# A change to a kernel

A Trainium2 kernel in raw Bass. Each change is traced through the code before it is run; then its result is given, and at the end why.

## The inputs

The reference program's inputs, by name, type and shape:

~~~text
x: float32 [2, 256, 512]
ctx_4096: float32 [2, 512, 512]
L0_attn_Wq: float32 [512, 4096]
L0_attn_bq: float32 [4096]
L0_attn_Wk: float32 [512, 4096]
L0_attn_bk: float32 [4096]
L0_attn_Wv: float32 [512, 4096]
L0_attn_bv: float32 [4096]
L0_attn_Wo: float32 [4096, 512]
L0_attn_bo: float32 [512]
L0_attn_gq: float32 [4096]
L0_attn_gk: float32 [4096]
L0_xattn_x1_scale: float32 [1]
L0_xattn_x1_zp: float32 [1]
L0_xattn_x2_scale: float32 [1]
L0_xattn_x2_zp: float32 [1]
L0_ffn_base_W: float32 [512, 512]
L0_ffn_base_b: float32 [512]
L0_ffn_router_W: float32 [15, 512]
L0_ffn_router_b: float32 [15]
L0_ffn_A: float32 [8, 16, 512]
L0_ffn_B: float32 [8, 512, 16]
L0_ffn_expert_map: int32 [15]
~~~

## The kernel

This version passes the check below. Parts that the changes do not touch are left out, as marked.

~~~python
from contextlib import ExitStack
import concourse.bass as bass
from concourse import mybir
F32 = mybir.dt.float32
F32R = mybir.dt.float32r
BF16 = mybir.dt.bfloat16
I32 = mybir.dt.int32
ALU = mybir.AluOpType
ACT = mybir.ActivationFunctionType
AX = mybir.AxisListType
P = 128
B, S, D = 2, 256, 512
T = B * S
NT = T // P
NC = D // P
SKV = 512
NH, DH = 32, 128
NP = NH // 2
NS = 2 * NH
PW = 2 * DH
INNER = NH * DH
NE, RK, NR = 8, 16, 15
RA = P + NR + 1
EPS_LN, EPS_RMS = 1e-5, 1e-6
ROUND = 12582912.0
WARM_UP = 10
MID = 128.0
QMIN, QMAX = 0.0, 255.0
assert QMIN == 0.0
U1 = 2 * NH
def decoder_layer(nc, x, ctx_t, wk, wq, wv, wo, bk, bq, bv, bo, gk, gq, qscal, ra_w, base_b, router_b, bm_w,
                  expert_map, out):
    st = ExitStack()
    with st:
        def sem(name):
            return st.enter_context(nc.semaphore(name))
        def bank(name, shape, dt=F32):
            return st.enter_context(nc.psum_tensor(name, shape, dt))
        base = (nc.sbuf_base + 63) // 64 * 64
        top = [base]
        def place(name, shape, dt, at=None):
            size = {F32: 4, F32R: 4, BF16: 2, I32: 4}[dt]
            for n in shape[1:]:
                size *= n
            if at is None:
                at = top[0]
                top[0] += (size + 31) // 32 * 32
            return nc.alloc_sbuf_tensor_at(name, shape, dt, offset=at), at
        def here(name, shape, dt, at=None):
            return place(name, shape, dt, at)[0]
# ... lines 51 to 100 left out
        KS = T * 4
# ... lines 102 to 107 left out
        ctx_kept = nc.dram_tensor("ctx_kept", (P, B * NC, SKV), BF16, kind="Internal").ap()
# ... lines 109 to 111 left out
        bb_b = here("bb_b", [P, D], F32, k_at + 14 * KS)
        wo_30_hi = here("wo_30_hi", [P, D], F32R, k_at + 5 * KS)
        wo_30_lo = here("wo_30_lo", [P, D], F32R, k_at + 6 * KS)
        k_31_hi = here("k_31_hi", [P, T], F32R, k_at + 7 * KS)
        k_31_lo = here("k_31_lo", [P, T], F32R, k_at + 8 * KS)
# ... lines 117 to 174 left out
        w_hi_done = sem("w_hi_done")
        w_lo_dve = sem("w_lo_dve")
        w_lo_pool = sem("w_lo_pool")
        proj_ready = sem("proj_ready")
        squared = sem("squared")
# ... lines 180 to 203 left out
        v_hi_done = sem("v_hi_done")
        v_lo_done = sem("v_lo_done")
        wo_used = sem("wo_used")
        qs_landed = sem("qs_landed")
# ... lines 208 to 261 left out
        def last_halves():
            return [p_flat[NT - 1][:, 0:PW], acc[1][:, 0:PW]]
        def out_parts():
            whole = [(t, slice(0, D), p_flat[t]) for t in range(NT - 1)]
            return whole + [(NT - 1, slice(g * PW, (g + 1) * PW), half) for g, half in enumerate(last_halves())]
        def peeled(n, first, end):
            return isinstance(n, int) and first <= n < end
        def head(a, h):
            return a[:, bass.ds(h, 1), :].rearrange("p a t -> p (a t)")
        def column(a, h):
            return a[:, bass.ds(h, 1)]
        def parts(n):
            return [w[:, n, 0:NC * DH].rearrange("p (c n) -> p c n", c=NC) for w in (w_hi, w_lo)]
        def pair_parts(n):
            return [w[:, n, :].rearrange("p (c n) -> p c n", c=NC) for w in (w_hi, w_lo)]
        block = st.enter_context(nc.Block())
        @block.sync
        def _(sp):
# ... lines 280 to 282 left out
                sp.dma_start(raw[:, r, :], wk[r]).then_inc(w_landed[r], 16)
            for dst, src in ((bk_c, bk), (bq_c, bq), (bv_c, bv), (g_c, gk), (gq_c, gq)):
                sp.dma_start(dst[:], src).then_inc(const_landed, 16)
            def load_heads(w, i, before):
                for r in range(4):
                    sp.wait_ge(w_lo_dve, before + 4 * i + r - 3)
                    sp.dma_start(raw[:, r, :], w[bass.ds(4 * i + r, 1)].rearrange("a p n -> (a p) n")
                                 ).then_inc(w_landed[r], 16)
            sp.dma_start(qs_b[:], qscal.partition_broadcast(P)).then_inc(qs_landed, 16)
            for i in range(1, NH // 4):
                load_heads(wk, i, 0)
                if i <= NT:
                    g = slice(2 * (i - 1), 2 * i)
                    sp.dma_start(ctx_f[:, g, :], ctx_t[:, g, :]).then_inc(ctx_landed[i - 1], 16)
                if i == NT:
                    sp.dma_start(bo_b[:], bo.partition_broadcast(P)).then_inc(x_bo_landed, 16)
                    for t in range(NT):
                        sp.dma_start(xb[:, t, :], x[t]).then_inc(x_bo_landed, 16)
            sp.wait_ge(ctx_quantised, B * NC // 2)
            sp.dma_start(ctx_kept, ctx_k[:]).then_inc(ctx_kept_out, 16)
            with sp.Fori(0, NH // 4) as i:
                load_heads(wq, i, NH)
            def load_wv(pair, c, n):
                sp.dma_start(raw[:, n, :], wv[bass.ds(2 * pair + c, 1)].rearrange("a p n -> (a p) n")
                             ).then_inc(w_landed[n], 16)
            def load_wo(h):
                sp.dma_start(raw[:, 1, :], wo[bass.ds(h, 1)].rearrange("a p n -> (a p) n")
                             ).then_inc(w_landed[1], 16)
            for n in range(4):
                sp.wait_ge(w_lo_dve, U1 - 3 + n if n < 2 else U1 + n - 1)
                load_wv(n // 2, n % 2, n % 2)
            def pair_loads(p):
                for j in range(3 if peeled(p, NP - 1, NP) else 4):
                    if peeled(p, 0, 1) and j < 2:
                        sp.wait_ge(w_lo_dve, U1 + 3 + j)
                    else:
                        sp.wait_ge(w_lo_pool, 4 * p + j - 1)
                    if j % 2:
                        load_wo(2 * p + j // 2)
                    else:
                        load_wv(p + 2, j // 2, 0)
            pair_loads(0)
            with sp.Fori(1, 8) as p:
                pair_loads(p)
            pair_loads(8)
            pair_loads(9)
            sp.wait_ge(scores_ready, 2 * 18)
            pair_loads(10)
            sp.dma_start(wo_last_f[:], wo[NH - 1]).then_inc(wo_last_landed, 16)
            sp.dma_start(ra_f[:], ra_w).then_inc(ra_landed, 16)
            sp.dma_start(bm_f[:], bm_w).then_inc(bm_landed, 16)
            sp.dma_start(bb_b[:], base_b.partition_broadcast(P)).then_inc(base_b_landed, 16)
            sp.dma_start(rb_b[:], router_b.partition_broadcast(P)).then_inc(router_b_landed, 16)
            sp.dma_start(em_i[:], expert_map.partition_broadcast(P)).then_inc(map_landed, 16)
            pair_loads(11)
            sp.wait_ge(scores_ready, 2 * 22)
            sp.wait_ge(ctx_kept_out, 16)
            sp.dma_start(ctx_q[:], ctx_kept).then_inc(ctx_back, 16)
            for p in range(12, NP - 1):
                pair_loads(p)
            pair_loads(NP - 1)
            for n, (t, cols, y) in enumerate(out_parts()):
                sp.wait_ge(out_done, n + 1)
                sp.dma_start(out[t][:, cols], xn[:, t, cols]).then_inc(stored, 16)
            sp.wait_ge(stored, 16 * (NT + 1))
        def column_sums(pe, b):
            if b == 0:
                pe.wait_ge(ctx_back, 16)
                pe.wait_ge(ones_b_made, 1)
            for c in range(NC):
                mm = pe.matmul(p_flat[b], ones_b[:], ctx_q[:, b * NC + c, :], start=(c == 0), stop=(c == NC - 1))
            mm.then_inc(col_sums_ready, 1)
        def add_column_part(pe, t):
            if t % 2 == 0:
                pe.wait_ge(col_lo_done, t // 2 + 1)
            pe.wait_ge(linear_done, t + 1)
            pe.matmul(acc[t][:], ident_r[:], corr_hi[:, t // 2, :], start=False, stop=False, skip_group_check=True)
            pe.matmul(acc[t][:], ident_r[:], corr_lo[:, t // 2, :], start=False, stop=True, skip_group_check=True
                      ).then_inc(col_part_added, 1)
        def transpose_q1(pe, t):
            pe.wait_ge(q1_done, t + 1)
            if t >= 2:
                pe.wait_ge(q1t_out, t - 1)
            for c in range(NC):
                mm = pe.transpose(p_flat[2 + t % 2][:, c * P:(c + 1) * P], xn[:, t, c * P:(c + 1) * P], ident[:])
            mm.then_inc(q1t_ready, 1)
        def quant_product(pe, t):
            pe.wait_ge(q1t_out, t + 1)
            if t >= 2:
                pe.wait_ge(x2_done, t - 1)
            elif t == 1:
                pe.wait_ge(col_lo_done, 2)
            for c in range(NC):
                mm = pe.matmul(p_flat[t % 2], q1t[:, t, c, :], ctx_q[:, t // 2 * NC + c, :], start=(c == 0),
                               stop=(c == NC - 1))
            mm.then_inc(product_ready, 1)
        def row_sums(pe):
            for t in range(NT):
                for c in range(NC):
                    mm = pe.matmul(p_flat[3][:, t:t + 1], q1t[:, t, c, :], ones_b[:, 0:1],
                                   start=(c == 0), stop=(c == NC - 1))
            mm.then_inc(row_sums_ready, 1)
        def transpose_x3(pe, t):
            pe.wait_ge(x3_normed, t + 1)
            for c in range(NC):
                mm = pe.transpose(acc[t][:, c * P:(c + 1) * P], xn[:, t, c * P:(c + 1) * P], ident[:])
            mm.then_inc(x3t_ready, 1)
        def low_rank(pe, t):
# ... lines 391 to 401 left out
            mm.then_inc(low_rank_ready, 1)
        def base_out(pe, t, chunks=range(NC)):
            tt = slice(t * P, (t + 1) * P)
            if t == 0 and chunks[0] == 0:
                pe.wait_ge(w_lo_pool, NS - 1)
            if t < 2:
                pe.wait_ge(x2_done, 3 + t)
            elif t == 3:
                pe.wait_ge(row_part_done, 1)
            if t < NT - 1:
# ... lines 412 to 414 left out
            for dst, g in groups:
                for c in chunks:
                    hi, lo = [w[:, g, c * PW:(c + 1) * PW] for w in (w_hi, w_lo)]
                    pe.matmul(dst, xnt_hi[:, c, tt], hi, start=(c == 0), stop=False, skip_group_check=True)
# ... lines 419 to 421 left out
        def _(pe):
# ... lines 423 to 430 left out
            def first_unit():
# ... lines 432 to 434 left out
                for g in range(2):
                    pe.wait_ge(xt_hi, 1 + 2 * g)
                    tk = slice(g * S, (g + 1) * S)
                    for c in range(NC):
                        pe.matmul(p_flat[2][:, tk], hi[:, c, :], xnt_hi[:, c, tk], start=(g == 0 and c == 0), stop=False,
                                  skip_group_check=True)
                    if g == 0:
# ... lines 442 to 450 left out
            def project(i, r, before):
                u = before + 4 * i + r
                n = r % 2
                pe.wait_ge(w_lo_dve, u + 1)
                if not peeled(u, 0, 2):
                    pe.wait_ge(squared, u - 1)
                hi, lo = parts(n)
                for c in range(NC):
                    pe.matmul(p_flat[2 + n], hi[:, c, :], xnt_hi[:, c, :], start=(c == 0), stop=False)
                    pe.matmul(p_flat[2 + n], lo[:, c, :], xnt_hi[:, c, :], start=False, stop=False)
                    mm = pe.matmul(p_flat[2 + n], hi[:, c, :], xnt_lo[:, c, :], start=False, stop=(c == NC - 1))
                mm.then_inc(proj_ready, 1)
            def sum_squares(sums, dst, n):
                pe.wait_ge(summed, n)
                for t in range(NT):
                    mm = pe.matmul(dst[:, t:t + 1], sums[:, t * P:(t + 1) * P], ones[:, 0:1],
                                   start=True, stop=True)
                mm.then_inc(ssq_ready, 1)
# ... lines 469 to 481 left out
            project(0, 0, NH)
            project(0, 1, NH)
            sum_squares(acc_k, p_flat[0], NH)
            project(0, 2, NH)
            project(0, 3, NH)
            pe.wait_ge(diag_made, NT)
            pe.matmul(p_flat[1], ones[:], diag[:].rearrange("p t n -> p (t n)"), start=True, stop=True
                      ).then_inc(rkb_ready, 1)
            with pe.Fori(1, NH // 4) as i:
                for r in range(4):
                    project(i, r, NH)
            def scores(h, b, s=None):
                kh, kl, qh, ql = k_hi, k_lo, q_hi, q_lo
                if s is None:
                    s = 2 * h + b
                    if b == 0:
                        pe.wait_ge(kq_lo, 2 * h + 2)
                elif h == NH - 1:
                    kh, kl, qh, ql = k_31_hi, k_31_lo, q_31_hi, q_31_lo
                    pe.wait_ge(kq_31_lo, 2)
                if not peeled(s, 0, 1):
                    pe.wait_ge(exp_done, 2 * s)
                kb = slice(b * S, (b + 1) * S)
                for a in range(2):
                    qa = slice(b * S + a * P, b * S + (a + 1) * P)
                    pe.matmul(p_s[:, a, :], qh[:, qa], kh[:, kb], start=True, stop=False)
                    pe.matmul(p_s[:, a, :], ql[:, qa], kh[:, kb], start=False, stop=False)
                    mm = pe.matmul(p_s[:, a, :], qh[:, qa], kl[:, kb], start=False, stop=True)
                mm.then_inc(scores_ready, 1)
            def transpose_probs(s, b):
                pe.wait_ge(p_normed, s + 1)
                for m in range(2):
                    for a in range(2):
                        mm = pe.transpose(p_t[:, m, a * P:(a + 1) * P],
                                          probs[:, b, a, m * P:(m + 1) * P], ident[:])
                mm.then_inc(pt_ready, 1)
            def v_tile(pair, t, par, by, split):
                if t == 0:
                    pe.wait_ge(by, split)
                e = 2 * pair + t // 2
                if t % 2 == 0 and not peeled(e, 0, 1):
                    pe.wait_ge(v_lo_done, e)
                hi, lo = pair_parts(par)
                tt = slice(t * P, (t + 1) * P)
                for c in range(NC):
                    pe.matmul(p_v[:, t % 2, :], xnt_hi[:, c, tt], hi[:, c, :], start=(c == 0), stop=False)
                    pe.matmul(p_v[:, t % 2, :], xnt_hi[:, c, tt], lo[:, c, :], start=False, stop=False)
                    mm = pe.matmul(p_v[:, t % 2, :], xnt_lo[:, c, tt], hi[:, c, :], start=False,
                                   stop=(c == NC - 1))
                if t % 2:
                    mm.then_inc(v_ready, 1)
            def project_out(h, b):
                if b == 0:
                    pe.wait_ge(o_lo_done, h + 1)
                    pe.wait_ge(w_lo_pool, 2 * h + 2)
                for t in (2 * b, 2 * b + 1):
                    tt = slice(t * P, (t + 1) * P)
                    pe.matmul(acc[t][:], o_hi[:, tt], wo_hi[:], start=False, stop=False, skip_group_check=True)
                    pe.matmul(acc[t][:], o_lo[:, tt], wo_hi[:], start=False, stop=False, skip_group_check=True)
                    mm = pe.matmul(acc[t][:], o_hi[:, tt], wo_lo[:], start=False, stop=False,
                                   skip_group_check=True)
                if b == 1:
                    mm.then_inc(wo_used, 1)
            def project_last(n):
                w, b = n % 2, n // 2
                pe.wait_ge(o_lo_done, NH - 1 + n)
                if w == 0:
                    pe.wait_ge(w_lo_pool, NS - 2)
                else:
                    pe.wait_ge(wo_last_done, 1)
                oh, ol, wh, wl = ((o_hi, o_lo, wo_30_hi, wo_30_lo), (o_last_hi, o_last_lo, wo_last_hi, wo_last_lo))[w]
                for t in (2 * b, 2 * b + 1):
                    tt = slice(t * P, (t + 1) * P)
                    pe.matmul(acc[t][:], oh[:, tt], wh[:], start=False, stop=False, skip_group_check=True)
                    pe.matmul(acc[t][:], ol[:, tt], wh[:], start=False, stop=False, skip_group_check=True)
                    mm = pe.matmul(acc[t][:], oh[:, tt], wl[:], start=False, stop=(w == 1), skip_group_check=True)
                    if w == 1:
                        mm.then_inc(x1_ready, 1)
            def probs_v(s, within, b, par, half):
                pe.wait_ge(pt_lo_done, s + 1)
                for m in range(2):
                    cols = slice(within * DH, (within + 1) * DH)
                    vh, vl = v_hi[:, par, 2 * b + m, cols], v_lo[:, par, 2 * b + m, cols]
                    dst = p_o[:, half * S:(half + 1) * S]
                    pe.matmul(dst, vh, pt_hi[:, m, :], start=(m == 0), stop=False)
                    pe.matmul(dst, vl, pt_hi[:, m, :], start=False, stop=False)
                    mm = pe.matmul(dst, vh, pt_lo[:, m, :], start=False, stop=(m == 1))
                mm.then_inc(pv_done, 1)
            def pair(p, par, first=False):
                for j in range(4):
                    b = j % 2
                    h = 2 * p + j // 2
                    s = 2 * h + b
                    scores(h + b, 1 - b)
                    transpose_probs(s, b)
                    if first:
                        v_tile(p + 1, j, 1 - par, w_lo_dve, U1 + 4)
                    else:
                        v_tile(p + 1, j, 1 - par, w_lo_pool, 4 * p - 1)
                    if not (first and j < 2):
                        project_out(h - 1, b)
                    if j == 0:
                        pe.wait_ge(v_lo_done, 2 * p + 2)
                    probs_v(s, j // 2, b, par, b)
            def last_pair():
                for j in range(4):
                    s = NS - 4 + j
                    if j < 3:
                        scores(NH - 2 + (j + 1) % 2, (j + 1) // 2, s + 1)
                    transpose_probs(s, j % 2)
                    if j < 2:
                        project_out(NH - 3, j)
                    if j > 0:
                        project_last(j - 1)
                    if j == 0:
                        pe.wait_ge(v_lo_done, NH)
                    if j == 2:
                        column_sums(pe, 0)
                    probs_v(s, j % 2, j // 2, 1, j % 2)
                column_sums(pe, 1)
                project_last(3)
            v_tile(0, 0, 0, w_lo_dve, U1 + 2)
            v_tile(0, 1, 0, w_lo_dve, U1 + 2)
            sum_squares(acc_q, p_flat[2], U1)
            scores(0, 0)
            v_tile(0, 2, 0, w_lo_dve, U1 + 2)
            v_tile(0, 3, 0, w_lo_dve, U1 + 2)
            pe.wait_ge(ssq_out, 2)
            pair(0, 0, first=True)
            with pe.Fori(0, (NP - 6) // 2) as i:
                pair(2 * i + 1, 1)
                pair(2 * i + 2, 0)
            for p in range(NP - 5, NP - 1):
                pair(p, p % 2)
            last_pair()
            transpose_q1(pe, 0)
            add_column_part(pe, 0)
            add_column_part(pe, 1)
            quant_product(pe, 0)
            transpose_q1(pe, 1)
            quant_product(pe, 1)
            add_column_part(pe, 2)
            transpose_q1(pe, 2)
            add_column_part(pe, 3)
            transpose_q1(pe, 3)
            quant_product(pe, 2)
            transpose_x3(pe, 0)
            quant_product(pe, 3)
            row_sums(pe)
            transpose_x3(pe, 1)
            low_rank(pe, 0)
            base_out(pe, 0, range(0, 2))
            transpose_x3(pe, 2)
            base_out(pe, 0, range(2, NC))
# ... lines 636 to 654 left out
        def _(act):
            def weights_hi(i, r, before, landed):
                u = before + 4 * i + r
                act.wait_ge(w_landed[r], 16 * (landed + i + 1))
                if not peeled(u, 0, 2):
                    act.wait_ge(proj_ready, u - 1)
                act.copy(w_hi[:, r % 2, 0:NC * DH], raw[:, r, :]).then_inc(w_hi_done, 1)
            def take(i, r, before, dst, bias):
                u = before + 4 * i + r
                act.wait_ge(proj_ready, u + 1)
                if not peeled(u, 0, 2):
                    act.wait_ge(summed, u - 1)
                h = 4 * i + r
                if peeled(u, U1 - 1, U1):
                    act.activation(square[:, r % 2, :], p_flat[2 + r % 2], ACT.Square, bias=column(bias, h)
                                   ).then_inc(squared, 1)
# ... lines 671 to 677 left out
            def normalise_x(t):
                act.wait_ge(ln_shift, t // 2 + 1)
                act.activation(xin[:, t, :], xin[:, t, :], ACT.Identity, scale=rstd[:, t:t + 1],
                               bias=x_bias[:, t:t + 1]).then_inc(ln_done_act, 1)
# ... lines 682 to 706 left out
            with act.Fori(1, NH // 4) as i:
                for r in range(4):
                    weights_hi(i, r, NH, NH // 4)
                    take(i if r >= 2 else i - 1, (r - 2) % 4, NH, q_all, bq_c)
            def pair_weights_hi(n, buf, half_, landed):
                act.wait_ge(w_landed[n], 16 * (NH // 2 + landed))
                act.copy(w_hi[:, buf, half_ * 512:(half_ + 1) * 512], raw[:, n, :]).then_inc(w_hi_done, 1)
            def split_k_hi(h):
                act.copy(k_hi[:], head(k_all, h)).then_inc(kq_hi, 1)
            def split_q_hi(h):
                act.copy(q_hi[:], head(q_all, h)).then_inc(kq_hi, 1)
            def v_half_hi(pair, e, par):
                act.wait_ge(v_ready, 2 * pair + e + 1)
                act.copy(v_hi[:, par, 2 * e:2 * e + 2, :], p_v[:]).then_inc(v_hi_done, 1)
            def exps(s, b, n):
                act.wait_ge(nb_done, s + 1)
                for a in range(2):
                    act.activation(probs[:, n, a, :], p_s[:, a, :], ACT.Exp, bias=nbias[:, n, a:a + 1],
                                   scale=rq_t[:, 2 * b + a:2 * b + a + 1], accum_out=rsum[:, n, a:a + 1]
                                   ).then_inc(exp_done, 1)
# ... lines 727 to 730 left out
            act.wait_ge(proj_ready, U1 - 1)
            pair_weights_hi(0, 0, 0, 1)
            pair_weights_hi(1, 0, 1, 1)
            take(NH // 4 - 1, 2, NH, q_all, bq_c)
            take(NH // 4 - 1, 3, NH, q_all, bq_c)
            pair_weights_hi(0, 1, 0, 2)
            v_half_hi(0, 0, 0)
            pair_weights_hi(1, 1, 1, 2)
            exps(0, 0, 0)
            v_half_hi(0, 1, 0)
            def column_part(b):
                act.wait_ge(col_sums_ready, b + 1)
                act.activation(corr_hi[:, b, :], p_flat[b], ACT.Copy, scale=qc[:, 3:4]
                               ).then_inc(col_part_done, 1)
            def last_out_hi(n):
                act.wait_ge(pv_done, NS - 3 + n)
                cols = slice(n // 2 * S, (n // 2 + 1) * S)
                h = NH - 2 + n % 2
                act.activation((o_hi, o_last_hi)[n % 2][:, cols], p_o[:, n % 2 * S:(n % 2 + 1) * S], ACT.Identity,
                               bias=bv_c[:, h:h + 1]).then_inc(o_hi_done, 1)
            def head_out_hi(h):
                act.wait_ge(pv_done, 2 * h)
                act.activation(o_hi[:], p_o[:], ACT.Identity, bias=column(bv_c, h - 1)).then_inc(o_hi_done, 1)
            def late_hi(n):
                if n == 0:
                    act.wait_ge(wo_last_landed, 16)
                    act.copy(wo_last_hi[:], wo_last_f[:]).then_inc(wo_last_hi_done, 1)
                elif n == 1:
                    act.wait_ge(ra_landed, 16)
                    act.copy(ra_hi[:], ra_f[:]).then_inc(rab_hi_done, 1)
                elif n == 2:
                    act.wait_ge(bm_landed, 16)
                    act.copy(bm_hi[:], bm_f[:]).then_inc(rab_hi_done, 1)
                elif n == 3:
                    act.copy(k_31_hi[:], k_all[:, NH - 1, :]).then_inc(kq_31_hi, 1)
                else:
                    act.copy(q_31_hi[:], q_all[:, NH - 1, :]).then_inc(kq_31_hi, 1)
            def probs_hi(s):
                act.wait_ge(pt_ready, s + 1)
                act.copy(pt_hi[:], p_t[:]).then_inc(pt_hi_done, 1)
            def pair(p, par):
                for j in range(4):
                    b = j % 2
                    h = 2 * p + j // 2
                    s = 2 * h + b
                    if b == 0 and not peeled(h, 0, 1):
                        head_out_hi(h)
                    if b == 0:
                        act.wait_ge(scores_ready, 2 * h + 2)
                        split_k_hi(h + 1)
                        if not peeled(s, 0, 1):
                            split_q_hi(h + 1)
                    probs_hi(s)
                    if peeled(s, 0, 1):
                        split_q_hi(1)
                    exps(s + 1, 1 - b, 1 - b)
                    if b == 1:
                        v_half_hi(p + 1, j // 2, 1 - par)
                        act.wait_ge(w_landed[1], 16 * (NH // 2 + 3 + 2 * p + j // 2))
                        if not peeled(h, 0, 1):
                            act.wait_ge(wo_used, h)
                        act.copy(wo_hi[:], raw[:, 1, :]).then_inc(w_hi_done, 1)
                    else:
                        pair_weights_hi(0, par, j // 2, 3 + 2 * p + j // 2)
                    if b == 1 and peeled(s, 47, 56):
                        late_hi((s - 47) // 2)
            def last_pair():
                p = NP - 1
                for j in range(4):
                    s = NS - 4 + j
                    if j == 0:
                        head_out_hi(NH - 2)
                    else:
                        last_out_hi(j - 1)
                    probs_hi(s)
                    if j < 3:
                        exps(s + 1, (j + 1) // 2, (j + 1) % 2)
                    if j == 0:
                        pair_weights_hi(0, 1, 0, 3 + 2 * p)
                        act.wait_ge(w_landed[1], 16 * (NH // 2 + 3 + 2 * p))
                        act.copy(wo_30_hi[:], raw[:, 1, :]).then_inc(w_hi_done, 1)
                    elif j == 2:
                        pair_weights_hi(0, 1, 1, 4 + 2 * p)
                column_part(0)
                last_out_hi(3)
            pair(0, 0)
            with act.Fori(0, (NP - 6) // 2) as i:
                pair(2 * i + 1, 1)
                pair(2 * i + 2, 0)
            for p in range(NP - 5, NP - 1):
                pair(p, p % 2)
            last_pair()
            def linear(t):
                act.wait_ge(coef_ready, t // 2 + 1)
                act.activation(xn[:, t, :], acc[t][:], ACT.Relu, scale=cs[:, t:t + 1], bias=cb[:, t:t + 1]
                               ).then_inc(linear_done, 1)
            def keep_x1(t):
                act.wait_ge(col_part_added, t + 1)
                act.copy(x_res[:, t, :], acc[t][:]).then_inc(x1_kept, 1)
            def q1_out(t):
                act.wait_ge(q1t_ready, t + 1)
                act.activation(q1t[:, t, :, :].rearrange("p c n -> p (c n)"), p_flat[2 + t % 2], ACT.Identity,
                               bias=qc[:, 7:8]).then_inc(q1t_out, 1)
            def normalise(t):
                act.wait_ge(coef_ready, 3 + t)
                act.activation(xn[:, t, :], x_res[:, t, :], ACT.Identity, scale=rstd[:, t:t + 1],
                               bias=cb[:, t:t + 1]).then_inc(x3_normed, 1)
            def x3_hi(t):
                act.wait_ge(x3t_ready, t + 1)
                act.copy(xnt_hi[:, :, t * P:(t + 1) * P], acc[t][:].rearrange("p (c n) -> p c n", c=NC)
                         ).then_inc(x3_hi_done, 1)
            column_part(1)
            linear(0)
            linear(1)
            q1_out(0)
            keep_x1(0)
            keep_x1(1)
            q1_out(1)
# ... lines 849 to 867 left out
        def _(pool):
# ... lines 869 to 881 left out
            def add_square(i, r, before, sums):
                u = before + 4 * i + r
                pool.wait_ge(squared, u + 1)
                if not peeled(u, 0, 1):
                    pool.wait_ge(summed, u)
                pool.tensor_tensor(sums[:], sums[:], square[:, r % 2, :], ALU.add).then_inc(summed, 1)
# ... lines 888 to 895 left out
                add_square(0, r, NH, acc_q)
            with pool.Fori(1, NH // 4) as i:
                for r in range(4):
                    add_square(i, r, NH, acc_q)
            def chunk_lo(dst, hi, slot, n):
                pool.wait_ge(w_hi_done, U1 + n + 1)
                pool.tensor_tensor(dst, raw[:, slot, :], hi, ALU.subtract).then_inc(w_lo_pool, 1)
            def pair_chunk_lo(buf, half_, slot, n):
                cols = slice(half_ * 512, (half_ + 1) * 512)
                chunk_lo(w_lo[:, buf, cols], w_hi[:, buf, cols], slot, n)
            def split_kq_lo(h):
                pool.wait_ge(kq_hi, 2 * h + 1)
                pool.tensor_tensor(k_lo[:], head(k_all, h), k_hi[:], ALU.subtract).then_inc(kq_lo, 1)
                pool.wait_ge(kq_hi, 2 * h + 2)
                pool.tensor_tensor(q_lo[:], head(q_all, h), q_hi[:], ALU.subtract).then_inc(kq_lo, 1)
            pool.wait_ge(ssq_out, 2)
            pool.tensor_tensor(rq_t[:], ssq[:], mhalf[:], ALU.pow).then_inc(rms_done, 1)
            def mark_experts():
                pool.wait_ge(map_landed, 16)
                pool.tensor_copy(emf[:], em_i[:]).then_inc(made, 1)
                pool.wait_ge(made, 6)
                for e in range(NE):
                    ins = pool.tensor_scalar(onehot[:, e, :], emf[:], float(e), None, ALU.is_equal)
                ins.then_inc(experts_marked, 1)
            def pair(p, par):
                for j in range(4):
                    h = 2 * p + j // 2
                    if j % 2 == 0:
                        split_kq_lo(h + 1)
                        pair_chunk_lo(par, j // 2, 0, 4 + 4 * p + j)
                    else:
                        chunk_lo(wo_lo[:], wo_hi[:], 1, 4 + 4 * p + j)
                    if peeled(p, NP - 5, NP - 4) and j == 0:
                        pool.memset(ones_b[:], 1.0).then_inc(ones_b_made, 1)
            def last_pair():
                n = 4 + 4 * (NP - 1)
                pair_chunk_lo(1, 0, 0, n)
                chunk_lo(wo_30_lo[:], wo_30_hi[:], 1, n + 1)
                pair_chunk_lo(1, 1, 0, n + 2)
            pair(0, 0)
            with pool.Fori(0, (NP - 6) // 2) as i:
                pair(2 * i + 1, 1)
                pair(2 * i + 2, 0)
            for p in range(NP - 5, NP - 1):
                pair(p, p % 2)
            last_pair()
            for g in range(2):
                pool.wait_ge(var_ready, g + 1)
                pool.tensor_tensor(rstd[:, 2 * g:2 * g + 2], vare[:, 2 * g:2 * g + 2], mhalf[:, 0:2], ALU.pow
                                   ).then_inc(rstd_ready, 1)
            mark_experts()
            for t in range(NT):
                pool.wait_ge(var_ready, 3 + t)
                pool.tensor_tensor(rstd[:, t:t + 1], vare[:, t:t + 1], mhalf[:, 0:1], ALU.pow).then_inc(rstd_ready, 1)
            pool.wait_ge(base_b_landed, 16)
            pool.wait_ge(x3_normed, NT)
            for t in range(NT):
                pool.tensor_tensor(x_res[:, t, :], x_res[:, t, :], bb_b[:], ALU.add).then_inc(base_b_added, 1)
        @block.vector
        def _(dve):
            links = 0
            def link(ins):
                nonlocal links
                links += 1
                ins.then_inc(chain, 1)
                dve.wait_ge(chain, links)
            def later(ins):
                nonlocal links
                links += 1
                ins.then_inc(chain, 1)
                return links
            def done(n):
                dve.wait_ge(chain, n)
            def x_stats(t):
                dve.wait_ge(x_landed[t], 16)
                return later(dve.bn_stats(stats[:, t, :], xin[:, t, :]))
            def aggregate(t, n):
                done(n)
                return later(dve.bn_aggr(mv[:, t, :], stats[:, t, :]))
            def x_variance(t, n):
                done(n)
                dve.tensor_scalar(vare[:, t:t + 1], mv[:, t, 1:2], EPS_LN, None, ALU.add).then_inc(ln_var, 1)
            def x_shift(t):
                dve.wait_ge(ln_rstd, t + 1)
                dve.scalar_tensor_tensor(out=x_bias[:, t:t + 1], in0=mv[:, t, 0:1], scalar=-1.0,
                                         in1=rstd[:, t:t + 1], op0=ALU.mult, op1=ALU.mult).then_inc(ln_shift, 1)
            def normalise_x(t):
                dve.wait_ge(ln_rstd, t + 1)
                dve.tensor_scalar(xin[:, t, :], xin[:, t, :], mv[:, t, 0:1], rstd[:, t:t + 1],
                                  ALU.subtract, ALU.mult).then_inc(ln_done, 1)
# ... lines 986 to 1003 left out
            def weights_lo(i, r, before):
                dve.wait_ge(w_hi_done, before + 4 * i + r + 1)
                n = r % 2
                dve.tensor_tensor(w_lo[:, n, 0:NC * DH], raw[:, r, :], w_hi[:, n, 0:NC * DH], ALU.subtract
                                  ).then_inc(w_lo_dve, 1)
            def norm_k(i, r):
                h = 4 * i + r
                dve.scalar_tensor_tensor(out=head(k_all, h), in0=head(k_all, h), scalar=column(g_c, h),
                                         in1=rkb[:], op0=ALU.mult, op1=ALU.mult).then_inc(k_normed, 1)
# ... lines 1013 to 1023 left out
            def quant_constants():
                dve.wait_ge(qs_landed, 16)
                dve.reciprocal(qc[:, 0:1], qs_b[:, 0:1])
                dve.reciprocal(qc[:, 1:2], qs_b[:, 2:3])
                dve.tensor_tensor(qc[:, 2:3], qs_b[:, 0:1], qs_b[:, 2:3], ALU.mult)
                dve.tensor_scalar(qc[:, 7:8], qs_b[:, 0:1], 0.0, -(ROUND + MID), ALU.mult, ALU.add)
                dve.tensor_scalar(qc[:, 3:4], qs_b[:, 1:2], -1.0, MID, ALU.mult, ALU.add)
                link(dve.tensor_scalar(qc[:, 4:5], qs_b[:, 3:4], -1.0, MID, ALU.mult, ALU.add))
                link(dve.tensor_tensor(qc[:, 3:4], qc[:, 3:4], qc[:, 2:3], ALU.mult))
                dve.tensor_tensor(qc[:, 5:6], qc[:, 4:5], qc[:, 2:3], ALU.mult)
                link(dve.scalar_tensor_tensor(out=qc[:, 6:7], in0=qc[:, 4:5], scalar=float(D), in1=qc[:, 3:4],
                                              op0=ALU.mult, op1=ALU.mult))
            def quantise_ctx(g, step):
                n = slice(2 * g, 2 * g + 2)
                c = ctx_f[:, n, :]
                if step == 0:
                    dve.wait_ge(ctx_landed[g], 16)
                    dve.tensor_scalar(c, c, qc[:, 1:2], qs_b[:, 3:4], ALU.mult, ALU.add).then_inc(ctx_step, 1)
                elif step == 1:
                    dve.wait_ge(ctx_step, 2 * g + 1)
                    dve.tensor_scalar(c, c, QMIN, QMAX, ALU.max, ALU.min).then_inc(ctx_step, 1)
# ... lines 1045 to 1048 left out
            def split_x(t, step):
                if step == 0:
                    dve.wait_ge(x_bo_landed, 16 * (NT + 1))
                    dve.tensor_tensor(xb[:, t, :], xb[:, t, :], bo_b[:], ALU.add).then_inc(xb_step, 1)
                elif step == 1:
                    dve.wait_ge(xb_step, 2 * t + 1)
                    dve.tensor_copy(xb_hi[:, t, :], xb[:, t, :]).then_inc(xb_step, 1)
                else:
                    dve.wait_ge(xb_step, 2 * t + 2)
                    dve.tensor_tensor(xb_lo[:, t, :], xb[:, t, :], xb_hi[:, t, :], ALU.subtract
                                      ).then_inc(xb_lo_done, 1)
            for i in range(1, NH // 4):
                for r in range(4):
                    weights_lo(i, r, 0)
                    n = 4 * (i - 1) + r - 3
                    if n < 0:
                        if r == 2:
                            quant_constants()
                    elif n < 12:
                        quantise_ctx(n // 3, n % 3)
                    elif n < 24:
                        split_x(n // 3 - 4, n % 3)
            def mean_squares(src, n):
                dve.wait_ge(ssq_ready, n)
                dve.tensor_scalar(ssq[:], src[:, 0:NT], 1.0 / INNER, EPS_RMS, ALU.mult, ALU.add
                                  ).then_inc(ssq_out, 1)
# ... lines 1075 to 1091 left out
            def slot_max(s, b, n):
                dve.wait_ge(scores_ready, s + 1)
                dve.tensor_reduce(nmax[:, n, :], p_s[:], AX.X, ALU.max, negate=True).then_inc(max_done, 1)
                dve.wait_ge(max_done, s + 1)
                dve.tensor_tensor(nbias[:, n, :], nmax[:, n, :], rq_t[:, 2 * b:2 * b + 2], ALU.mult
                                  ).then_inc(nb_done, 1)
            def slot_norm(s, n):
                dve.wait_ge(exp_done, 2 * s + 2)
                dve.reciprocal(rinv[:, n, :], rsum[:, n, :]).then_inc(rinv_done, 1)
                dve.wait_ge(rinv_done, s + 1)
                dve.tensor_scalar(probs[:, n, 0, :], probs[:, n, 0, :], rinv[:, n, 0:1], None, ALU.mult)
                dve.tensor_scalar(probs[:, n, 1, :], probs[:, n, 1, :], rinv[:, n, 1:2], None, ALU.mult
                                  ).then_inc(p_normed, 1)
            def v_half_lo(pair, e, par):
                dve.wait_ge(v_hi_done, 2 * pair + e + 1)
                dve.tensor_tensor(v_lo[:, par, 2 * e:2 * e + 2, :], p_v[:], v_hi[:, par, 2 * e:2 * e + 2, :],
                                  ALU.subtract).then_inc(v_lo_done, 1)
            def out_lo(h):
                dve.wait_ge(o_hi_done, h + 1)
                dve.scalar_tensor_tensor(out=o_lo[:], in0=p_o[:], scalar=column(bv_c, h), in1=o_hi[:],
                                         op0=ALU.add, op1=ALU.subtract).then_inc(o_lo_done, 1)
            def first_pairs_lo(n):
                dve.wait_ge(w_hi_done, U1 + n + 1)
                cols = slice(n % 2 * 512, n % 2 * 512 + 512)
                dve.tensor_tensor(w_lo[:, n // 2, cols], raw[:, n % 2, :], w_hi[:, n // 2, cols], ALU.subtract
                                  ).then_inc(w_lo_dve, 1)
# ... lines 1118 to 1122 left out
            first_pairs_lo(2)
            v_half_lo(0, 0, 0)
            mean_squares(p_flat[2], 2)
            first_pairs_lo(3)
            dve.wait_ge(rms_done, 2)
            slot_max(0, 0, 0)
            slot_norm(0, 0)
            v_half_lo(0, 1, 0)
            def last_out_lo(n):
                dve.wait_ge(o_hi_done, NH - 1 + n)
                cols = slice(n // 2 * S, (n // 2 + 1) * S)
                h = NH - 2 + n % 2
                dve.scalar_tensor_tensor(out=(o_lo, o_last_lo)[n % 2][:, cols], in0=p_o[:, n % 2 * S:(n % 2 + 1) * S],
                                         scalar=bv_c[:, h:h + 1], in1=(o_hi, o_last_hi)[n % 2][:, cols],
                                         op0=ALU.add, op1=ALU.subtract).then_inc(o_lo_done, 1)
            def late_lo(n):
                if n == 0:
                    dve.wait_ge(wo_last_hi_done, 1)
                    dve.tensor_tensor(wo_last_lo[:], wo_last_f[:], wo_last_hi[:], ALU.subtract
                                      ).then_inc(wo_last_done, 1)
                elif n == 1:
                    dve.wait_ge(rab_hi_done, 1)
                    dve.tensor_tensor(ra_lo[:], ra_f[:], ra_hi[:], ALU.subtract).then_inc(rab_lo_done, 1)
                elif n == 2:
                    dve.wait_ge(rab_hi_done, 2)
                    dve.tensor_tensor(bm_lo[:], bm_f[:], bm_hi[:], ALU.subtract).then_inc(rab_lo_done, 1)
                elif n == 3:
                    dve.wait_ge(kq_31_hi, 1)
                    dve.tensor_tensor(k_31_lo[:], k_all[:, NH - 1, :], k_31_hi[:], ALU.subtract).then_inc(kq_31_lo, 1)
                else:
                    dve.wait_ge(kq_31_hi, 2)
                    dve.tensor_tensor(q_31_lo[:], q_all[:, NH - 1, :], q_31_hi[:], ALU.subtract).then_inc(kq_31_lo, 1)
            def probs_lo(s):
                dve.wait_ge(pt_hi_done, s + 1)
                dve.tensor_tensor(pt_lo[:], p_t[:], pt_hi[:], ALU.subtract).then_inc(pt_lo_done, 1)
            def pair(p, par):
                for j in range(4):
                    b = j % 2
                    h = 2 * p + j // 2
                    s = 2 * h + b
                    if b == 0 and not peeled(h, 0, 1):
                        out_lo(h - 1)
                    slot_max(s + 1, 1 - b, 1 - b)
                    probs_lo(s)
                    slot_norm(s + 1, 1 - b)
                    if b == 1:
                        v_half_lo(p + 1, j // 2, 1 - par)
                    if b == 1 and peeled(s, 49, 58):
                        late_lo((s - 49) // 2)
            pair(0, 0)
            with dve.Fori(0, (NP - 6) // 2) as i:
                pair(2 * i + 1, 1)
                pair(2 * i + 2, 0)
            for p in range(NP - 5, NP - 1):
                pair(p, p % 2)
            def stats1(t):
                dve.wait_ge(x1_ready, t + 1)
                return later(dve.bn_stats(stats[:, t, :], acc[t][:]))
            def pair_variance(g, n):
                t0 = 2 * g
                done(n)
                later(dve.bn_aggr(mv[:, t0, :], stats[:, t0, :]))
                done(later(dve.bn_aggr(mv[:, t0 + 1, :], stats[:, t0 + 1, :])))
                dve.tensor_scalar(vare[:, t0:t0 + 2], mv[:, t0:t0 + 2, 1], EPS_LN, None, ALU.add
                                  ).then_inc(var_ready, 1)
            def pair_coefficients(g):
                a = slice(2 * g, 2 * g + 2)
                dve.wait_ge(rstd_ready, g + 1)
                link(dve.tensor_scalar(cs[:, a], rstd[:, a], qc[:, 0:1], None, ALU.mult))
                link(dve.tensor_tensor(cm[:, a], mv[:, a, 0], cs[:, a], ALU.mult))
                dve.tensor_scalar(cb[:, a], cm[:, a], -1.0, qs_b[:, 1:2], ALU.mult, ALU.add).then_inc(coef_ready, 1)
            def quantise(t):
                dve.wait_ge(linear_done, t + 1)
                dve.tensor_scalar(xn[:, t, :], xn[:, t, :], QMAX, ROUND, ALU.min, ALU.add).then_inc(q1_done, 1)
            def second_sum(t):
                dve.wait_ge(x1_kept, t + 1)
                dve.wait_ge(product_ready, t + 1)
                dve.scalar_tensor_tensor(out=x_res[:, t, :], in0=p_flat[t % 2], scalar=qc[:, 2:3],
                                         in1=x_res[:, t, :], op0=ALU.mult, op1=ALU.add).then_inc(x2_done, 1)
            def column_lo(b):
                dve.wait_ge(col_part_done, b + 1)
                dve.scalar_tensor_tensor(out=corr_lo[:, b, :], in0=p_flat[b], scalar=qc[:, 3:4],
                                         in1=corr_hi[:, b, :], op0=ALU.mult, op1=ALU.subtract
                                         ).then_inc(col_lo_done, 1)
            def row_part():
                dve.wait_ge(row_sums_ready, 1)
                dve.tensor_scalar(rsd[:], p_flat[3][:, 0:NT], qc[:, 5:6], qc[:, 6:7], ALU.mult, ALU.add
                                  ).then_inc(row_part_done, 1)
            def stats3(t):
                dve.wait_ge(x2_done, t + 1)
                return later(dve.bn_stats(stats[:, t, :], x_res[:, t, :]))
            def variance3(t, n):
                done(n)
                link(dve.bn_aggr(mv[:, t, :], stats[:, t, :]))
                dve.tensor_scalar(vare[:, t:t + 1], mv[:, t, 1:2], EPS_LN, None, ALU.add).then_inc(var_ready, 1)
            def bias3(t):
                dve.wait_ge(rstd_ready, 3 + t)
                dve.scalar_tensor_tensor(out=cb[:, t:t + 1], in0=mv[:, t, 0:1], scalar=-1.0,
                                         in1=rstd[:, t:t + 1], op0=ALU.mult, op1=ALU.mult).then_inc(coef_ready, 1)
            def x3_lo(t):
                dve.wait_ge(x3_hi_done, t + 1)
                tt = slice(t * P, (t + 1) * P)
                dve.tensor_tensor(xnt_lo[:, :, tt], acc[t][:].rearrange("p (c n) -> p c n", c=NC),
                                  xnt_hi[:, :, tt], ALU.subtract).then_inc(x3_lo_done, 1)
            out_lo(NH - 3)
            slot_max(NS - 3, 0, 1)
            probs_lo(NS - 4)
            slot_norm(NS - 3, 1)
            last_out_lo(0)
            slot_max(NS - 2, 1, 0)
            probs_lo(NS - 3)
            slot_norm(NS - 2, 0)
            last_out_lo(1)
            slot_max(NS - 1, 1, 1)
            probs_lo(NS - 2)
            stats1(0)
            slot_norm(NS - 1, 1)
            last_out_lo(2)
            probs_lo(NS - 1)
            n = stats1(1)
            pair_variance(0, n)
            column_lo(0)
            last_out_lo(3)
            pair_coefficients(0)
            column_lo(1)
            quantise(0)
            stats1(2)
            n = stats1(3)
            pair_variance(1, n)
            quantise(1)
            second_sum(0)
            pair_coefficients(1)
            n0 = stats3(0)
            variance3(0, n0)
            quantise(2)
            second_sum(1)
            bias3(0)
            quantise(3)
            n1 = stats3(1)
            variance3(1, n1)
            second_sum(2)
            bias3(1)
            n2 = stats3(2)
            variance3(2, n2)
            x3_lo(0)
            second_sum(3)
            bias3(2)
            n3 = stats3(3)
            variance3(3, n3)
# ... lines 1272 to 1281 left out
            def wide(a):
                return a.unsqueeze(2).to_broadcast([P, NT, NR])
# ... lines 1284 to 1318 left out
def kernel(**inputs):
# ... lines 1320 to 1323 left out
    def per_head(w):
        return np.ascontiguousarray(w.reshape(NC, P, NH, DH).transpose(2, 1, 0, 3)).reshape(NH, P, NC * DH)
    def per_pair(w):
        n = w.shape[1] // PW
        t = w.reshape(2, 2, P, n, PW).transpose(3, 0, 2, 1, 4)
        return np.ascontiguousarray(t).reshape(2 * n, P, 2 * PW)
    def columns(v):
        return np.ascontiguousarray(v.reshape(NH, DH).T)
# ... lines 1332 to 1356 left out
    args = [nc.dram_tensor(k, v.shape, mybir.dt.from_np(v.dtype), kind="ExternalInput").ap()
            for k, v in arrays.items()]
    y = nc.dram_tensor("out_y", (NT, P, D), F32, kind="ExternalOutput").ap()
# ... lines 1360 to 1363 left out
~~~

## The check

Each version is built for the chip and then run in the instruction-level simulator with its race detector on. The run must end, and the outputs must be finite and agree with the reference within bounds. A version can fail by a data race, a semaphore race, a deadlock, NaN or inf, wrong values, a read of memory that it has not written, or a refusal by the build. The simulator fills memory that was never written with NaN and refuses most reads of bytes that still belong to an earlier tile. The race detector takes semaphore waits and drains, with what follows from them, as order. Queue order serves between TensorE's matmuls and transposes, except in the row-tile case below; on another engine it does not order a compute instruction's write after an earlier compute instruction's read, whatever the distance. It also counts as data races, when nothing orders them, two engines on one PSUM bank and 32-partition quadrant, reads included; two matmuls from different row tiles of one tiling mode into one bank and quadrant; and two Pool instructions in which different Q7 cores both read or both write the same 16 partitions, the cores being counted from each operand's start partition. A wait on an engine's compute instruction covers its earlier compute instructions. Most reads of SBUF or PSUM bytes last written under another tensor's name are refused, padding included.

## Change 1, to the kernel above

~~~diff
--- before.py
+++ after.py
@@ -515,20 +515,20 @@
                         mm = pe.transpose(p_t[:, m, a * P:(a + 1) * P],
                                           probs[:, b, a, m * P:(m + 1) * P], ident[:])
                 mm.then_inc(pt_ready, 1)
-            def v_tile(pair, t, par, by, split):
+            def v_tile(pair, t, par, by, split, chunks=range(NC)):
                 if t == 0:
                     pe.wait_ge(by, split)
                 e = 2 * pair + t // 2
-                if t % 2 == 0 and not peeled(e, 0, 1):
+                if t % 2 == 0 and 0 in chunks and not peeled(e, 0, 1):
                     pe.wait_ge(v_lo_done, e)
                 hi, lo = pair_parts(par)
                 tt = slice(t * P, (t + 1) * P)
-                for c in range(NC):
+                for c in chunks:
                     pe.matmul(p_v[:, t % 2, :], xnt_hi[:, c, tt], hi[:, c, :], start=(c == 0), stop=False)
                     pe.matmul(p_v[:, t % 2, :], xnt_hi[:, c, tt], lo[:, c, :], start=False, stop=False)
                     mm = pe.matmul(p_v[:, t % 2, :], xnt_lo[:, c, tt], hi[:, c, :], start=False,
                                    stop=(c == NC - 1))
-                if t % 2:
+                if t % 2 and NC - 1 in chunks:
                     mm.then_inc(v_ready, 1)
             def project_out(h, b):
                 if b == 0:
@@ -546,7 +546,7 @@
                 w, b = n % 2, n // 2
                 pe.wait_ge(o_lo_done, NH - 1 + n)
                 if w == 0:
-                    pe.wait_ge(w_lo_pool, NS - 2)
+                    pe.wait_ge(w_lo_pool, NS - 3)
                 else:
                     pe.wait_ge(wo_last_done, 1)
                 oh, ol, wh, wl = ((o_hi, o_lo, wo_30_hi, wo_30_lo), (o_last_hi, o_last_lo, wo_last_hi, wo_last_lo))[w]
@@ -576,6 +576,8 @@
                     transpose_probs(s, b)
                     if first:
                         v_tile(p + 1, j, 1 - par, w_lo_dve, U1 + 4)
+                    elif peeled(s, NS - 5, NS - 4):
+                        v_tile(p + 1, j, 1 - par, w_lo_pool, 4 * p - 1, range(0, NC - 1))
                     else:
                         v_tile(p + 1, j, 1 - par, w_lo_pool, 4 * p - 1)
                     if not (first and j < 2):
@@ -589,14 +591,18 @@
                     if j < 3:
                         scores(NH - 2 + (j + 1) % 2, (j + 1) // 2, s + 1)
                     transpose_probs(s, j % 2)
+                    if j == 0:
+                        v_tile(NP - 1, 3, 1, w_lo_pool, 0, range(NC - 1, NC))
+                    if j == 3:
+                        column_sums(pe, 0)
                     if j < 2:
                         project_out(NH - 3, j)
                     if j > 0:
                         project_last(j - 1)
                     if j == 0:
+                        pe.wait_ge(v_lo_done, NH - 1)
+                    if j == 2:
                         pe.wait_ge(v_lo_done, NH)
-                    if j == 2:
-                        column_sums(pe, 0)
                     probs_v(s, j % 2, j // 2, 1, j % 2)
                 column_sums(pe, 1)
                 project_last(3)
@@ -785,7 +791,8 @@
                         split_q_hi(1)
                     exps(s + 1, 1 - b, 1 - b)
                     if b == 1:
-                        v_half_hi(p + 1, j // 2, 1 - par)
+                        if not peeled(s, NS - 5, NS - 4):
+                            v_half_hi(p + 1, j // 2, 1 - par)
                         act.wait_ge(w_landed[1], 16 * (NH // 2 + 3 + 2 * p + j // 2))
                         if not peeled(h, 0, 1):
                             act.wait_ge(wo_used, h)
@@ -806,9 +813,10 @@
                     if j < 3:
                         exps(s + 1, (j + 1) // 2, (j + 1) % 2)
                     if j == 0:
-                        pair_weights_hi(0, 1, 0, 3 + 2 * p)
                         act.wait_ge(w_landed[1], 16 * (NH // 2 + 3 + 2 * p))
                         act.copy(wo_30_hi[:], raw[:, 1, :]).then_inc(w_hi_done, 1)
+                        v_half_hi(NP - 1, 1, 1)
+                        pair_weights_hi(0, 1, 0, 3 + 2 * p)
                     elif j == 2:
                         pair_weights_hi(0, 1, 1, 4 + 2 * p)
                 column_part(0)
@@ -929,8 +937,8 @@
                         pool.memset(ones_b[:], 1.0).then_inc(ones_b_made, 1)
             def last_pair():
                 n = 4 + 4 * (NP - 1)
-                pair_chunk_lo(1, 0, 0, n)
-                chunk_lo(wo_30_lo[:], wo_30_hi[:], 1, n + 1)
+                chunk_lo(wo_30_lo[:], wo_30_hi[:], 1, n)
+                pair_chunk_lo(1, 0, 0, n + 1)
                 pair_chunk_lo(1, 1, 0, n + 2)
             pair(0, 0)
             with pool.Fori(0, (NP - 6) // 2) as i:
@@ -1165,7 +1173,7 @@
                     slot_max(s + 1, 1 - b, 1 - b)
                     probs_lo(s)
                     slot_norm(s + 1, 1 - b)
-                    if b == 1:
+                    if b == 1 and not peeled(s, NS - 5, NS - 4):
                         v_half_lo(p + 1, j // 2, 1 - par)
                     if b == 1 and peeled(s, 49, 58):
                         late_lo((s - 49) // 2)
@@ -1232,6 +1240,7 @@
             slot_max(NS - 2, 1, 0)
             probs_lo(NS - 3)
             slot_norm(NS - 2, 0)
+            v_half_lo(NP - 1, 1, 1)
             last_out_lo(1)
             slot_max(NS - 1, 1, 1)
             probs_lo(NS - 2)
~~~

### Trace

1. Hunks in the diff's order.
   - `v_tile` gains `chunks`. The `v_lo_done` wait and the `v_ready` increment now depend on which chunks run. Touches `p_v`, `w_hi`, `w_lo`.
   - `project_last` waits for `w_lo_pool` at `NS - 3` = 61 instead of 62.
   - PE `pair`: slot s = 59 (p = 14, j = 3) runs chunks 0 to 2 only.
   - PE `last_pair`: chunk 3 runs at j = 0, `column_sums(pe, 0)` moves from j = 2 to j = 3, and the `v_lo_done` wait becomes 31 at j = 0 and 32 at j = 2.
   - ACT `pair`: `v_half_hi` is skipped at s = 59.
   - ACT `last_pair` at j = 0: `wo_30_hi` comes first, then `v_half_hi(15, 1, 1)`, then `pair_weights_hi(0, 1, 0, 33)`.
   - Pool `last_pair`: the `wo_30_lo` chunk comes first, the half-0 pair chunk second.
   - DVE: `v_half_lo(15, 1)` moves from s = 59 to after `slot_norm(NS - 2, 0)`.
   - The sync block is not touched.

2. Split accumulation of `v_tile(15, 3, 1)`. Does chunk 3 still add to chunks 0 to 2? Chunk 0 has `start=True` into `p_v[:, 1, :]`. Chunk 3 has `start=False`. Between them PE issues `project_out(28, 1)`, `probs_v(59)` into `p_o`, then scores into `p_s` and transposes into `p_t`. The printed names are distinct tiles, and none writes `p_v`. The bits stay set, so chunk 3 accumulates. The tile t = 2 finished earlier, and clearing bits at t = 3 leaves its data alone, as the Trainium skill's PSUM page states. `NC - 1 in chunks` gives exactly one increment, and `v_ready` reaches 32.

3. Weights under that late chunk. Chunk 3 reads columns 768 to 1023 of buffer 1. The ACT writer of columns 0 to 511 now follows `v_half_hi(15, 1, 1)`, which waits `v_ready >= 2*15 + 1 + 1` = 32. The writer of columns 512 to 1023 runs at j = 2, later still. Pool's `w_lo` writes follow through `w_hi_done`. The added `v_tile` call has t = 3, so its split argument 0 is never waited on. These overwrites are ordered.

4. `v_hi` and `v_lo` consumers. `probs_v` at j = 0 and 1 has b = 0 and reads rows 0 and 1 (half e = 30); `v_lo_done >= 31` covers it. At j = 2 and 3 it reads rows 2 and 3; `v_lo_done >= 32` covers it.

5. Could the moved halves deadlock? ACT at j = 0 needs `v_ready` 32, which PE supplies after `transpose_probs(60)`. That needs `p_normed` 61, from DVE's slot_norm on s = 60 in pair 14. ACT's `exps(61)` comes before `v_half_hi`. DVE's `v_half_lo(15, 1, 1)` needs `v_hi_done` 32 from ACT j = 0, while its preceding `slot_norm(62)` needs `exps` from ACT j = 1. PE waits for 32 only at j = 2, before `probs_v(62)`; its earlier `scores(63)` needs `exp_done` 126 from `exps(62)`. No cycle appears.

6. `column_sums(pe, 0)` writes `p_flat[0]`. The definition of `p_flat` is left out, but the earlier j = 2 placement, before s = 63 leaves `p_s`, fits `p_v`. At j = 3 the PE has already waited `v_lo_done >= 32`, so ACT and DVE have finished with `p_v`. ACT's `column_part(0)` comes after `probs_hi(63)`, and PE issues the column sums right after `transpose_probs(63)`. Neither waits backward.

7. Pool counts. Pairs 0 to 14 give 60 increments of `w_lo_pool`. The new last three are 61 = `wo_30_lo`, 62 = half 0, 63 = half 1. Waits on `w_hi_done` are 129, 130 and 131, and ACT produces `wo_30_hi`, half 0, half 1 in that order, so each matches. `project_last(0)` waiting for 61 gets `wo_30_lo`. `base_out` waits for 63 and gets all three.

8. `w_lo_pool` has another reader: sync. Which loads did the count 61 release? `pair_loads(15)` runs j in `range(3)` with `sp.wait_ge(w_lo_pool, 4 * p + j - 1)`:
   - j = 0: wait 59, `load_wv(17, 0, 0)` into `raw[:, 0, :]`, increment `w_landed[0]`.
   - j = 1: wait 60, `load_wo(30)` into `raw[:, 1, :]`.
   - j = 2: wait 61, `load_wv(17, 1, 0)` into `raw[:, 0, :]` again.

   A middle trip for comparison, p = 10, j = 2: wait 41, which is Pool's `pair_chunk_lo` for j = 0 of that pair, the last reader of `raw[:, 0, :]`. Before the change, 61 was that same chunk for p = 15.

9. After the change 61 is `chunk_lo(wo_30_lo[:], wo_30_hi[:], 1, n)`, which reads slot 1 only. Does anything else protect slot 0? The readers of the first contents are ACT `act.copy(w_hi[:, buf, ...], raw[:, n, :])` from `pair_weights_hi(0, 1, 0, 33)`, now after `wo_30_hi`, and Pool `pair_chunk_lo(1, 0, 0, n + 1)`, now after the increment to 61. Both come later than the event that releases sync. Sync has no other wait between j = 1 and j = 2. So the DMA for wv 35 writes `raw[:, 0, :]` with no order against ACT's copy and Pool's subtract of wv 34.

10. Can other waits imply order? Reaching 61 implies ACT waited `w_landed[1]`, the wo load, and copied it. It implies nothing on the reads of the latest `w_landed[0]` load. The Trainium skill's DMA page says two DMAs through the same engine are not ordered and only the full completion count shows landing. Pool's read comes after `w_hi_done` 130, which sync never observes before issuing. The overlap holds on every schedule, since the wait structure itself lacks the edge.

11. A side effect: both DMAs raise `w_landed[0]`. The memory conflict is taken as the first report. Values could come out wrong as well if the detector were absent, but it is on.

12. Weighing: the accumulation split, the `v` halves, the column sums and the Pool/ACT counts close. The reordered Pool chunks changed the meaning of `w_lo_pool` 61 for `pair_loads(NP - 1)` at j = 2, and that wait was left as it was. The forecast is a data race on `raw[:, 0, :]`, with a semaphore race on `w_landed[0]` as the nearest rival.

Verdict before the run: it fails with a data race (chance of passing: 4 in 100).

### Result

The version failed with a data race.

~~~text
RaceCondition: Single-core race (core 0)
WRITE(raw_65) without proper synchronization with prior op READ(raw_65) which is Pool instruction #204, but this WRITE is only synchronized with Pool instructions through #203. The current op is SDMA packets on HWDGE queue of SP (qSPDynamicHW) engines 0,1,2,3,4,5,6,7,8,9,10,11,12,13,14,15 (#157 on engine 0).
Prior Instruction I-3573 :  PL TensorTensor wait:S[w_hi_done]>=130 out=[dt.float32r@w_lo_68_set+1024:[[2048, 128], [1, 512]]] in=[dt.float32@raw_65_set:[[2048, 128], [1, 512]], dt.float32r@w_hi_67_set+1024:[[2048, 128], [1, 512]]] op=AluOpType.subtract  update:S[w_lo_pool]++1
Current Instruction I-415 :  SP DMACopy wait:S[w_lo_pool]>=61 out=[dt.float32@raw_65_set:[[2048, 128], [1, 512]]] in=[dt.float32@in_wv_set+2293760:[[512, 128], [1, 512]]] queue=qSPDynamicHW mode=Copy oob_is_err=True cce_op=AluOpType.bypass single_packet=False ant_dge_precooked=True  update:S[w_landed0]+=16
~~~

## Trying a fix

Steps 8 to 10 found this fault: I-415, the `j == 2` load in `pair_loads(NP - 1)`, waits for 61, but Pool's read of `raw`, I-3573 (#204), raises 62. Pool's reordered chunks set it off; that load's wait must become 62.

~~~diff
--- before.py
+++ after.py
@@ -317,5 +317,6 @@
                         sp.wait_ge(w_lo_dve, U1 + 3 + j)
                     else:
-                        sp.wait_ge(w_lo_pool, 4 * p + j - 1)
+                        late = 1 if peeled(p, NP - 1, NP) and j == 2 else 0
+                        sp.wait_ge(w_lo_pool, 4 * p + j - 1 + late)
                     if j % 2:
                         load_wo(2 * p + j // 2)
~~~

Count 62 follows Pool's subtract, which follows ACT's copy and its wait on `w_landed[0]`; so the slot's bytes and the semaphore are both ordered before the last load. Other trips keep their counts. No cycle arises: 62 needs only the `j == 0` load, `v_ready` 32 and ACT's copies, none of which needs the delayed load. The remaining risk is a second fault hidden behind this one, likely in the moved column sums, whose bank layout is left out. Chance of passing: 88 in 100.

The patched version passed the check.

The pass confirms that 62 is the right count for the slot-0 load; it was not run on a chip. The patch cures the fault and keeps all of the change: only chunk 35's load waits for one more Pool chunk, and no other printed wait needs it. The forecast's "62 needs only the `j == 0` load" is false: Pool's increment 61 comes first, and it needs `load_wo(30)` landed on `w_landed[1]` and copied to `wo_30_hi`.

## Why change 1 failed

The deciding rule comes from the code: where an awaited count alone protects a buffer that a load refills, that count must be one that is reached only after every reader of the buffer is done. Before the change, Pool's order of chunks met it, because the slot-0 subtract of the last pair came first and made the increment that the load awaited. A chip could be harmed as well (not run): the DMA may replace chunk 34 before ACT or Pool reads it.

The trace in hindsight. Steps 8 and 9 decided it: the awaited count had moved from the slot-0 chunk to the slot-1 chunk.

Step 10 is false in "The overlap holds on every schedule": the missing order holds on every schedule; overlap in time depends on the run. Step 9 is too strong in "Both come later than the event that releases sync": that holds for Pool's subtract in queue order, while nothing orders ACT's slot-0 copy either way against Pool's increment to 61.

Step 11 expected the memory conflict as the first report; the message names the DMA write against Pool's read. A semaphore race on `w_landed[0]` was not reported. In the patched version 62 implies that ACT's wait at 16 × 49 = 784 has passed.

Step 6 rested on the left-out definition of `p_flat`, step 2 on that of `p_v`; the patched version shows that the check accepts both moves.

To carry over. When a change reorders instructions that increment one counting semaphore, recount every wait on it in all engines, the sync queue's buffer loads included, and check that each awaited count is still reached only after the accesses that the wait is there to order: every reader of a buffer that a load refills, or the write that a later reader needs.
